# A change to a kernel

A Trainium2 kernel in raw Bass. Each change is traced through the code before it is run; then its result is given, and at the end why.

## The inputs

From the reference program:

~~~python
kernel_name = 'mk_seq_postln_d2_jaxref_r8_158de6'
~~~

The reference program's inputs, by name, type and shape:

~~~text
L0_attn_x: float32 [2, 1024, 128]
L0_attn_W_attn: float32 [128, 384]
L0_attn_b_attn: float32 [384]
L0_attn_W_proj: float32 [128, 128]
L0_attn_b_proj: float32 [128]
L0_attn_score_gain: float32 []
L0_ffn_gate_w: float32 [16, 128]
L0_ffn_Wg: float32 [16, 512, 128]
L0_ffn_Wu: float32 [16, 512, 128]
L0_ffn_Wd: float32 [16, 128, 512]
L0_ffn_Sg: float32 [256, 128]
L0_ffn_Su: float32 [256, 128]
L0_ffn_Sd: float32 [128, 256]
L1_attn_W_dq: float32 [128, 32]
L1_attn_W_uq: float32 [32, 128]
L1_attn_W_dkv: float32 [128, 32]
L1_attn_W_uk: float32 [32, 128]
L1_attn_W_uv: float32 [32, 128]
L1_attn_W_o: float32 [128, 128]
L1_ffn_Wg: float32 [128, 8]
L1_ffn_W1: float32 [8, 128, 256]
L1_ffn_W3: float32 [8, 128, 256]
L1_ffn_W2: float32 [8, 256, 128]
~~~

## The kernel

This version passes the check below. Parts that the changes do not touch are left out, as marked.

~~~python
from contextlib import ExitStack
import concourse.bass as bass
from concourse import mybir
F32 = mybir.dt.float32
BF16 = mybir.dt.bfloat16
F16 = mybir.dt.float16
I32 = mybir.dt.int32
U32 = mybir.dt.uint32
ALU = mybir.AluOpType
ACT = mybir.ActivationFunctionType
AX = mybir.AxisListType
P = 128
B = 2
T = 1024
NT = B * T // P
KT = T // P
H = 16
D = P // H
HQ = 4
NQ = B * H // HQ
BANK = 512
# ... lines 22 to 24 left out
EPS_LN = 1e-5
# ... lines 26 to 78 left out
E0 = 16
# ... lines 80 to 85 left out
E1 = 8
TOP = 2
# ... lines 88 to 91 left out
CH = B * T // BANK
CT = BANK // P
# ... lines 94 to 103 left out
XR = P + 2 * E1
LT = (TOP * T + E1 * (P - 1)) // P
NL = B * LT
# ... lines 107 to 111 left out
def build(nc, a, out):
    with ExitStack() as whole:
        def sem(name):
            return whole.enter_context(nc.semaphore(name))
        def dram(name, shape, dt):
            return nc.dram_tensor(name, shape, dt, kind="Internal").ap()
        def sb(name, shape, dt, scope=whole):
            return scope.enter_context(nc.sbuf_tensor(name, shape, dt))
# ... lines 120 to 127 left out
        tail_ps = whole.enter_context(nc.psum_tensor("tail_ps", [P, T], F32))
        acc_ps = whole.enter_context(nc.psum_tensor("acc_ps", [P, T], F32))
        slots = [*causal_ps, tail_ps]
        banks = [t[:, h * BANK:(h + 1) * BANK] for t in (causal_ps[0], causal_ps[1], tail_ps, acc_ps)
                 for h in range(2)]
        X = sb("X", [P, NT, XR], F32)
        XT = sb("XT", [P, NT * P], F32)
        Y = sb("Y", [P, KT, B * P], F32)
        ident = sb("ident", [P, P], F32)
        Z = sb("Z", [P, NT, P], F32)
        stats = sb("stats", [P, NT, 6], F32)
        mean_var = sb("mean_var", [P, NT, 2], F32)
        spread_sb = sb("spread_sb", [P, 2, NT], F32)
        eps_ln = sb("eps_ln", [P, 1], F32)
        w_proj = sb("w_proj", [P, P], F32)
        w_o = sb("w_o", [P, P], F32)
# ... lines 144 to 153 left out
        ones1 = sb("ones1", [P, 1], F32)
# ... lines 155 to 159 left out
        gate1 = sb("gate1", [P, E1], F32)
        gate_c = sb("gate_c", [P, E1], F32)
        w_o_t = sb("w_o_t", [P, P], F32)
        w_o_gate = sb("w_o_gate", [P, E1], F32)
        x_gate = sb("x_gate", [P, NT, E1], F32)
# ... lines 165 to 197 left out
        dve_chain = sem("dve_chain")
# ... lines 199 to 202 left out
        raw_sb = sem("raw_sb")
# ... lines 204 to 241 left out
        S = sb("S", [P, NT, E0], F32, M)
# ... lines 243 to 308 left out
        F = ExitStack()
        GG = sb("GG", [P, NT, E1], F32, F)
# ... lines 311 to 316 stand in the diff
        GW = sb("GW", [P, NT, E1], F32, F)
        counts = sb("counts", [TE, B], F32, F)
        padded_i = sb("padded_i", [E1, 2, B], I32, F)
        padded = sb("padded", [E1, B], F32, F)
        picked_at = sb("picked_at", [P, TOP, TE], F32, F)
        slot_f = sb("slot_f", [P, TOP * KT], F32, F)
        to_slot = sb("to_slot", [P, B, TOP * KT], I32, F)
        begun = sb("begun", [P, LT, E1], F32, F)
        expert_1 = sb("expert_1", [P, LT], F32, F)
        expert_i = sb("expert_i", [P, NL], I32, F)
        is_expert = sb("is_expert", [P, B, LT, E1], F32, F)
# ... lines 328 to 330 left out
        chosen = sb("chosen", [P, 2, LT, E1], F32, F)
        w_slot = sb("w_slot", [P, B, 2, LT], F32, F)
        to_row = sb("to_row", [P, NL], I32, F)
        SR1 = sb("SR1", [P, LT, XR], F32, F)
        SR = [SR0, SR1]
# ... lines 336 to 342 left out
        ln_var = sem("ln_var")
        ln_std = sem("ln_std")
        ln_rec = sem("ln_rec")
        ln_stat = sem("ln_stat")
        ln_x = sem("ln_x")
# ... lines 348 to 381 left out
        weights = [sem(f"weights{k}") for k in range(4)]
# ... lines 383 to 388 left out
        out_sb = sem("out_sb")
# ... lines 390 to 416 left out
        f_max = sem("f_max")
        f_exp = sem("f_exp")
        f_sel = sem("f_sel")
        f_step_ps = sem("f_step_ps")
        f_step_sb = sem("f_step_sb")
        f_slots = sem("f_slots")
        f_rows = sem("f_rows")
        late_masked = sem("late_masked")
        f_experts = sem("f_experts")
        f_sent = [sem(f"f_sent{b}") for b in range(B)]
        f_weighed = sem("f_weighed")
# ... lines 428 to 452 left out
        def _(sp):
# ... lines 454 to 557 left out
            for b in range(B):
# ... lines 559 to 561 left out
                sp.dma_start(rows[:, :, P + E1:XR], pad_to[:, b * LT:(b + 1) * LT, :]).then_inc(zeros_out, 16)
# ... lines 563 to 579 left out
            for b in range(B):
                sp.wait_ge(f_sent[b], 16 * KT * TOP)
                if b == 1:
                    sp.wait_ge(exp_done, HQ * NS * NQ)
                sp.dma_start(SR[b][:, 0:CT, :], sorted_rows[b][0:CT * P, :].rearrange("(j p) w -> p j w", p=P)
                             ).then_inc(weights[b], 16)
                for m in range(2):
                    first, upto = (CT, LT // 2) if m == 0 else (LT // 2, LT)
                    sp.dma_start(SR[b][:, first:upto, :],
                                 sorted_rows[b][first * P:upto * P, :].rearrange("(j p) w -> p j w", p=P)
                                 ).then_inc(weights[2 + b], 16)
            for b in range(B):
                sp.wait_ge(scattered[b], 16 * (NH * E0 // 2 + LT))
                for n in range(b * CH // B, (b + 1) * CH // B):
                    for c, z in enumerate((Z, Z_two)):
                        first = c * B * T + n * BANK
                        sp.dma_start(z[:, n * CT:(n + 1) * CT, :],
# ... lines 597 to 603 stand in the diff
        @block.tensor
        def _(pe):
            pe.wait_ge(w_qk_in, 16)
# ... lines 607 to 874 left out
            def turn_rows(b):
                for n in range(b * CH // B, (b + 1) * CH // B):
                    pe.wait_ge(ln_x, CH + n + 1)
# ... lines 878 to 886 left out
            def values(b, dst):
                for i in range(KT):
# ... lines 889 to 894 stand in the diff
            latent_of(0)
            for m in range(2):
# ... lines 897 to 900 left out
            queries_or_keys(1, 0, acc_ps)
            pe.wait_ge(rest_done, 2 * REP * B + 2)
# ... lines 903 to 908 stand in the diff
                for i, k0, w in MAX_JOBS[c][1]:
                    diag = k0 + w == (i + 1) * P
# ... lines 911 to 929 left out
            def turn_max(g, slot=tail_ps):
                pe.wait_ge(mx_ready, g + 1)
                pe.transpose(slot[0:HQ * KT, 0:P], mxt[:, :, :], ident[:, :]).then_inc(mx_full, 1)
# ... lines 933 to 962 left out
            def turn_exp(g, slot=tail_ps):
                pe.wait_ge(e_out, g + 1)
                for i in range(KT):
                    mm = pe.transpose(slot[:, i * P:(i + 1) * P], Esb[:, i * P:(i + 1) * P], ident[:, :])
                mm.then_inc(e_turned, 1)
# ... lines 968 to 982 left out
            for g in range(2):
                pe.wait_ge(max_in[g], 16 * STACK_DMAS)
                for i in range(len(MAX)):
                    if (g, i) == (0, 2):
                        pe.wait_ge(raw_sb, 2)
# ... lines 988 to 1005 stand in the diff
                    first_job(g, i)
            pe.wait_ge(first_max, 2 * len(MAX))
            def turn_half(b, banks_of):
                for n, bank in zip(range(b * CH // B, (b + 1) * CH // B), banks_of):
                    turn_y(1, n, bank)
            def project_one(n, bank):
                pe.wait_ge(yt_sb, CH + n + 1)
                for i in range(CT):
                    mm = pe.matmul(banks[bank][:, i * P:(i + 1) * P], YT[:, n % 2, i * P:(i + 1) * P], w_o[:, :],
                                   start=True, stop=True)
                mm.then_inc(out_full, 1)
            def route_half(b, bank):
                pe.wait_ge(yt_sb, CH + (b + 1) * CH // B)
                for i in range(KT):
                    mm = pe.matmul(banks[bank][:, i * E1:(i + 1) * E1],
                                   YT[:, i // CT, i % CT * P:(i % CT + 1) * P], w_o_gate[:, :], start=True, stop=True)
                mm.then_inc(f_logits, 1)
            def count_half(b, bank):
                pe.wait_ge(masks_ready, 5)
                pe.wait_ge(f_sel, b + 1)
# ... lines 1026 to 1036 stand in the diff
                pe.matmul(at, lower_t[:, :], sel[:, b * KT:(b + 1) * KT, :].rearrange("p t e -> p (t e)"),
                          start=True, stop=False)
                pe.matmul(at, counts[:, b:b + 1].broadcast_to([TE, P]), tile_before[:, :], start=False, stop=False)
                pe.matmul(at, padded[:, b:b + 1].broadcast_to([E1, P]), expert_before[:, :], start=False, stop=True
                          ).then_inc(f_step_ps, 1)
            def exp_quad(g, k, par, with_max, first=False, turn_maxima=True, beside=None):
                pe.wait_ge(exp_in[par], 16 * (STACK_DMAS + 1) * (k + 1))
                if with_max:
                    pe.wait_ge(max_in[par], 16 * STACK_DMAS * (k + 2))
                for hh in range(2):
                    run_all(exp_scores(g, par, 0, hh))
                if first:
                    turn_max(1, acc_ps)
                    pe.wait_ge(m_sb, 2)
                else:
                    if turn_maxima:
                        turn_max(g + 1)
                    run_all(exp_sums(g - 1, 1 - par, NS - 1))
                run_all(exp_scores(g, par, 0, 2))
                if not first:
                    pe.wait_ge(m_sb, g + 2 if turn_maxima else NQ)
                    at_least(pe, e_normed, g - 1)
                    if not turn_maxima:
                        pe.wait_ge(f_slots, 1)
                        pe.wait_ge(f_experts, 1)
                        pe.wait_ge(z_sb, CH + CH // B)
                    turn_exp(g - 1)
                run_all(exp_scores(g, par, 0, 3))
                for s in range(1, NS):
                    jobs = [cut for hh in range(HQ) for cut in exp_scores(g, par, s, hh)]
                    jobs = jobs[:2] + spread(jobs[2:], exp_sums(g, par, s - 1))
                    run_all(among(jobs, max_part(g + 2, par, s)) if with_max else
                            among(jobs, beside[s]) if beside else jobs)
            exp_quad(0, 0, 0, True, first=True)
            exp_quad(1, 0, 1, True)
            with pe.Fori(1, NQ // 2 - 1) as j:
                exp_quad(2 * j, j, 0, True)
                exp_quad(2 * j + 1, j, 1, True)
            def turn_first_half():
                pe.wait_ge(e_normed, NQ - 2)
                turn_half(0, (4, 5))
            def project_second():
                pe.wait_ge(z_sb, CH + 1)
# ... lines 1080 to 1087 stand in the diff
                    pe.wait_ge(weights[2 + b], 16 * (3 * E0 // 4 + 2))
                if i == 0:
                    pe.wait_ge(weights[b], 16 * (3 * E0 // 4 + 1))
                    pe.wait_ge(f_slots, b + 1)
                pe.wait_ge(xt_sb, 2 * CH + NG * b + i)
                for k, j in enumerate(GROUPS[i]):
                    mm = pe.transpose(banks[5][:, k * P:(k + 1) * P], SR[b][:, j, 0:P], ident[:, :])
# ... lines 1095 to 1118 left out
            run_all(exp_sums(NQ - 1, 1, NS - 1))
            def project_third():
                project_one(2, 7)
# ... lines 1122 to 1135 stand in the diff
                        pe.wait_ge(f_experts, b + 1)
                        turn_sorted(b, 0)
# ... lines 1138 to 1145 stand in the diff
        def _(act):
            def rests(layer, b, n, m):
                return 2 * REP * b + 2 * n + m + 1 if layer == 0 else 2 * REP * B + 2 * (REP - 1) * b + 2 * (n - 1) + m + 1
# ... lines 1149 to 1182 left out
            def evacuate(g, half):
                act.wait_ge(step_summed, NS * (g + 1) - 1 + half)
# ... lines 1185 to 1220 left out
            def deviation(layer, n):
                act.wait_ge(ln_var, CH * layer + n + 1)
                act.activation(spread_sb[:, 0, n * CT:(n + 1) * CT], mean_var[:, n * CT:(n + 1) * CT, 1], ACT.Sqrt,
                               bias=eps_ln[:, 0:1]).then_inc(ln_std, 1)
# ... lines 1225 to 1274 left out
            for m in range(2):
                act.wait_ge(proj_full, 2 * (B + 1) + m + 1)
                act.activation(projE[:, 2 + m, :], (acc_ps, causal_ps[1])[m][:, :], ACT.Copy).then_inc(raw_sb, 1)
            act.wait_ge(v_full, 2 * B)
            act.activation(Y[:, :, P:2 * P], tail_ps[:, :].rearrange("p (i c) -> p i c", c=P), ACT.Copy).then_inc(v_sb, 1)
            for n in range(REP):
                for m, parts in enumerate((q_parts, k_parts)):
                    if n:
                        act.wait_ge(rest_done, rests(1, 1, n, m))
                    else:
                        act.wait_ge(raw_sb, m + 1)
# ... lines 1286 to 1290 left out
            def exps_of(g, par, s, hh):
# ... lines 1292 to 1295 left out
                act.activation(EX[:, rp, hh, 0:width], causal_ps[hh % 2][:, 0:width], ACT.Exp,
                               scale=float(D) ** -0.5).then_inc(exp_done, 1)
            def exp_evacuate(g):
# ... lines 1299 to 1311 stand in the diff
                        exps_of(g, par, s, hh)
                        if (s, hh) == (0, 1) and not first:
                            exp_evacuate(g - 1)
                        for after in beside:
                            if after[0] == (s, hh):
                                after[1]()
            exp_quad(0, 0, first=True)
            exp_quad(1, 1)
# ... lines 1320 to 1326 stand in the diff
                at_least(act, f_hid, q - 1)
                act.activation(act_f[:, q % 2, :], banks[q % 2][:, 0:F1], ACT.Silu).then_inc(f_act, 1)
            def copy_hidden(q):
                act.wait_ge(f_hid_turned, q + 1)
# ... lines 1331 to 1337 stand in the diff
                if q < NL:
                    silu(q)
                if q:
                    copy_hidden(q - 1)
            for n in range(CH):
                deviation(3, n)
        @block.vector
        def _(dve):
            chained = [0]
            def link(ins):
                ins.then_inc(dve_chain, 1)
                chained[0] += 1
                dve.wait_ge(dve_chain, chained[0])
# ... lines 1351 to 1361 left out
            def take_rests(layer, b, rests, values=None):
                for n in range(REP - 1):
                    for m in range(2):
# ... lines 1365 to 1367 left out
                        dve.tensor_tensor(rest, src, pt[:, m, n, :],
                                          ALU.subtract).then_inc(rest_done, 1)
            for b in range(B):
                q, k = proj[:, 2 * b, :], proj[:, 2 * b + 1, :]
                dve.wait_ge(proj_full, 2 * b + 1)
                dve.tensor_scalar(q, causal_ps[0][:, :], b_cols[:, 0:1], gain_sign[:, :],
                                  ALU.add, ALU.mult).then_inc(rest_done, 1)
# ... lines 1375 to 1386 left out
            def take_corr():
                dve.wait_ge(corr_full, B)
                for b in range(B):
                    ins = dve.tensor_copy(corr[:, b * (NQ // B):(b + 1) * (NQ // B), 0:KT - 1, :],
# ... lines 1391 to 1424 left out
            def normalise(g, par, n):
# ... lines 1426 to 1431 left out
                if n == 1:
                    ins = dve.scalar_tensor_tensor(sums, raised[:, :, :, D + 1], 2.0, sums, ALU.mult, ALU.add)
                elif n == 2:
                    ins = dve.tensor_scalar(z, sums, 1.0 / T, 1e-6, ALU.mult, ALU.add)
                elif n == 3:
                    ins = dve.tensor_scalar(z, z, gain_inv[:, 0:1], None, ALU.mult)
                elif n == 4:
                    ins = dve.tensor_tensor(z2, z, z, ALU.mult)
                elif n == 5:
                    ins = dve.tensor_tensor(z4, z2, z2, ALU.mult)
                elif n == 6:
                    ins = dve.scalar_tensor_tensor(den, z4, 1e-6, raised[:, :, :, D], ALU.mult, ALU.add)
                elif n == 7:
                    ins = dve.reciprocal(w, den)
                else:
                    dve.tensor_tensor(y_of(g), raised[:, :, :, 0:D],
                                      w.unsqueeze(3).broadcast_to([P, KT, HQ, D]), ALU.mult).then_inc(normed, 1)
                    return
                ins.then_inc(norm_step, 1)
# ... lines 1451 to 1468 left out
            def residual(layer, n, bank):
# ... lines 1470 to 1472 left out
                dve.tensor_tensor(Z[:, n * CT:(n + 1) * CT, :], X[:, n * CT:(n + 1) * CT, 0:P],
                                  banks[bank].rearrange("p (i d) -> p i d", d=P), ALU.add).then_inc(z_sb, 1)
                dve.wait_ge(z_sb, CH * layer + n + 1)
            def moments(layer, n):
                for i in range(n * CT, (n + 1) * CT):
                    dve.bn_stats(stats[:, i, :], Z[:, i, :]).then_inc(ln_stat, 1)
                for i in range(n * CT, (n + 1) * CT):
                    dve.wait_ge(ln_stat, NT * layer + i + 1)
                    ins = dve.bn_aggr(mean_var[:, i, :], stats[:, i, :])
                ins.then_inc(ln_var, 1)
# ... lines 1483 to 1489 stand in the diff
                ins.then_inc(ln_x, 1)
            def layer_norm(layer, ready):
                for n in range(CH + 1):
# ... lines 1493 to 1495 left out
                    if n > 0:
                        standardise(layer, n - 1)
# ... lines 1498 to 1502 left out
            dve.tensor_tensor(S[:, :, :], got, row1[:, :].unsqueeze(2).broadcast_to([P, NT, E0]),
                              ALU.subtract).then_inc(row_max, 1)
# ... lines 1505 to 1507 left out
            dve.tensor_tensor(S[:, :, :], S[:, :, :], row3[:, :].unsqueeze(2).broadcast_to([P, NT, E0]),
                              ALU.mult).then_inc(probs, 1)
# ... lines 1510 to 1516 left out
            def search_round(r, between=None):
                for c in range(1, 4):
                    ins = dve.tensor_scalar(over[:, 2 * P * (c - 1):2 * P * c], sc_all, cand[:, c:c + 1].bitcast(F32), 0.0,
                                            ALU.is_ge, ALU.add, accum_out=count[:, c:c + 1])
                ins.then_inc(counted, 1)
                dve.tensor_scalar(two_bits[:, :], two_bits[:, :], 2, None, ALU.logical_shift_right).then_inc(search, 1)
# ... lines 1523 to 1525 left out
                dve.scalar_tensor_tensor(reached[:, :], banks[0][:, 0:4], CAP - 0.5, cand[:, :].bitcast(F32),
                                         ALU.is_ge, ALU.mult).then_inc(search, 1)
                dve.wait_ge(search, 4 * r + 2)
                dve.tensor_reduce(thr[:, :].bitcast(F32), reached[:, :], AX.X, ALU.max).then_inc(search, 1)
# ... lines 1530 to 1570 left out
            half = NT // 2 * E0
# ... lines 1572 to 1578 left out
            for q in range(2):
# ... lines 1580 to 1582 left out
                for h in range(NH):
                    ins = dve.tensor_tensor(turned_l[:, q, h, :, :], own_hi[:, :, :],
# ... lines 1585 to 1598 left out
            def hidden(j, k):
                for m in range(I0 // P):
# ... lines 1601 to 1603 left out
                    dve.tensor_tensor(hid_e[:, k % 2, m, :], act_e[:, m, :], banks[2 + m][:, CAP:2 * CAP],
                                      ALU.mult).then_inc(hid_done, 1)
            def weigh(j, k):
# ... lines 1607 to 1609 left out
                for h in range(NH):
                    ins = dve.tensor_scalar(out_e[:, k, h, :], banks[6 + k % 2][:, h * P:(h + 1) * P],
                                            w_tok[:, k, h:h + 1], None, ALU.mult)
                ins.then_inc(out_sb, 1)
# ... lines 1614 to 1624 left out
            take_tokens(0, 0)
            four_experts(0, first=True)
            with dve.Fori(1, E0 // 4 - 1) as j:
# ... lines 1628 to 1633 stand in the diff
                dve.tensor_tensor(Z[:, chunk, :], Z[:, chunk, :], Z_odd[:, chunk, :], ALU.add).then_inc(z_summed, 1)
                dve.wait_ge(z_summed, n + 1)
            for b in range(B):
# ... lines 1637 to 1640 left out
                for n in chunks:
                    standardise(1, n)
# ... lines 1643 to 1646 left out
            def row_max_of(g, par, n):
                half = n % 2
# ... lines 1649 to 1651 left out
            def parts_of_max(g, par):
# ... lines 1653 to 1664 left out
                def then(n, ins):
                    ins.then_inc(m_chain, 1)
# ... lines 1667 to 1672 left out
            def exp_normalise(g):
                got = (acc_ps if isinstance(g, int) and g == NQ - 1 else tail_ps)[:, :].rearrange(
# ... lines 1675 to 1677 left out
                dve.reciprocal(d3, got[:, :, :, D]).then_inc(e_chain, 1)
                dve.wait_ge(e_chain, g + 1)
                dve.tensor_tensor(y_of(g), got[:, :, :, 0:D],
                                  d3.unsqueeze(3).broadcast_to([P, KT, HQ, D]), ALU.mult).then_inc(e_normed, 1)
            for i in range(2 * len(MAX)):
# ... lines 1683 to 1697 stand in the diff
            parts_of_max(1, 1)
            def max_quad(k, par, first=False):
# ... lines 1700 to 1712 left out
            def gate_logits(b, bank):
                tiles = slice(b * KT, (b + 1) * KT)
                dve.wait_ge(f_logits, b + 1)
                link(dve.tensor_tensor(GG[:, tiles, :], banks[bank][:, 0:TE].rearrange("p (i e) -> p i e", e=E1),
                                       x_gate[:, tiles, :], ALU.add))
            def gate_ranks(b):
                tiles = slice(b * KT, (b + 1) * KT)
                mine = GG[:, tiles, :].unsqueeze(3).broadcast_to([P, KT, E1, E1])
# ... lines 1721 to 1763 stand in the diff
                dve.tensor_copy(padded[:, b:b + 1], padded_i[:, 1, b:b + 1]).then_inc(f_step_sb, 1)
# ... lines 1765 to 1771 stand in the diff
                link(ins)
                link(dve.tensor_reduce(slot_f[:, :], picked_at[:, :, :].rearrange("p c (t e) -> p (c t) e", e=E1),
                                       AX.X, ALU.add))
                dve.tensor_copy(to_slot[:, b, :], slot_f[:, :]).then_inc(f_slots, 1)
                link(dve.tensor_tensor(begun[:, :, :], tile_start[:, :].unsqueeze(2).broadcast_to([P, LT, E1]),
                                       banks[bank][:, P + TE:P + TE + E1].unsqueeze(1).broadcast_to([P, LT, E1]), ALU.is_ge))
                link(dve.tensor_reduce(expert_1[:, :], begun[:, :, :], AX.X, ALU.add))
                dve.tensor_tensor(is_expert[:, b, :, :], expert_1[:, :].unsqueeze(2).broadcast_to([P, LT, E1]),
# ... lines 1780 to 1796 stand in the diff
                if s >= 2:
                    past = s - 2
                    dve.wait_ge(f_up, LT * (past // NG) + GROUPS[past % NG][-1] + 1)
# ... lines 1800 to 1806 left out
            def weigh_out(q):
                dve.wait_ge(f_y, q + 1)
                dve.wait_ge(f_weighed, q // LT + 1)
                dve.tensor_scalar(y_out[:, q, :], banks[4][:, 0:P], w_slot[:, q // LT, 0, q % LT:q % LT + 1], None, ALU.mult).then_inc(f_out, 1)
            def add_both(n):
                chunk = slice(n * CT, (n + 1) * CT)
                dve.wait_ge(z_in[n], 16 * (2 + TOP))
                link(dve.tensor_tensor(Z[:, chunk, :], Z[:, chunk, :], X[:, chunk, 0:P], ALU.add))
                dve.tensor_tensor(Z[:, chunk, :], Z[:, chunk, :], Z_two[:, chunk, :], ALU.add).then_inc(z_summed, 1)
                dve.wait_ge(z_summed, CH + n + 1)
                moments(3, n)
            def hide_late(s, hh):
                dve.wait_ge(exp_done, HQ * NS * (NQ - 1) + HQ * s + hh + 1)
                for _, at, _ in pieces(s)[0]:
                    diag = EX[:, (1 + s) % 2, hh, at:at + P]
                    ins = dve.tensor_tensor(diag, diag, mask_f[:, :], ALU.min)
                ins.then_inc(late_masked, 1)
# ... lines 1824 to 1826 left out
            gate_logits(0, 4)
            gate_ranks(0)
# ... lines 1829 to 1841 stand in the diff
                    if (s, hh) == (0, 2):
                        exp_normalise(NQ - 2)
                    hide_late(s, hh)
            def sum_second(n):
# ... lines 1846 to 1855 stand in the diff
                if q < NL:
# ... lines 1857 to 1863 stand in the diff
                if q > 1:
                    weigh_out(q - 2)
            for b in range(B):
                chunks = range(b * CH // B, (b + 1) * CH // B)
# ... lines 1868 to 1874 stand in the diff
            pool.affine_select(out=ident[:, :], in_=ident[:, :], compare_op=ALU.is_equal, fill=0.0, base=0,
                               pattern=[[-1, P]], channel_multiplier=1).then_inc(consts, 1)
# ... lines 1877 to 1892 left out
            def quad(g, par, last=False):
                for s in range(NS):
# ... lines 1895 to 1904 left out
                    for n, (_, at, width) in enumerate(pieces(s)[0]):
                        cols = slice(at, at + (width if n else P))
                        pool.wait_ge(masked, n_masks + n + 1)
                        ins = pool.tensor_tensor(R4[:, rp, :, cols], R4[:, rp, :, cols], R4[:, rp, :, cols], ALU.mult)
                    ins.then_inc(fourth_pool, 1)
# ... lines 1910 to 1940 left out
            def make(ins):
                ins.then_inc(pool_chain, 1)
                made[0] += 1
                pool.wait_ge(pool_chain, made[0])
# ... lines 1945 to 2034 left out
            for n in range(REP - 1):
                for m in range(2):
                    rest = projE[:, 2 + m, :]
                    pool.wait_ge(part_done, 2 * REP * (B + 1) + 2 * n + m + 1)
                    pool.tensor_tensor(rest, rest, pt[:, m, n, :], ALU.subtract).then_inc(rest_done, 1)
            def hide_later(g, par, take=True):
                for s in range(NS):
                    for hh in range(HQ):
                        pool.wait_ge(exp_done, HQ * NS * g + HQ * s + hh + 1)
                        pool.tensor_tensor(pacer[:, par, s, hh:hh + 1], eps_ln[:, :], eps_ln[:, :], ALU.add)
                        for _, at, _ in pieces(s)[0]:
                            diag = EX[:, (par + s) % 2, hh, at:at + P]
                            ins = pool.affine_select(out=diag, in_=diag, compare_op=ALU.is_ge, fill=0.0, base=0,
                                                     pattern=[[1, P]], channel_multiplier=-1)
                        ins.then_inc(exp_masked, 1)
# ... lines 2050 to 2059 left out
            make(pool.memset(mask_f[:, :], 3.0e38))
            make(pool.affine_select(out=mask_f[:, :], in_=mask_f[:, :], compare_op=ALU.is_ge, fill=0.0, base=0,
                                    pattern=[[1, P]], channel_multiplier=-1))
            make(pool.memset(lower[:, :, :], 1.0))
# ... lines 2064 to 2079 stand in the diff
                                        ).then_inc(scattered[q // LT], 16)
def _column_major(a):
    return a.reshape(a.shape[0], -1, HQ, D).transpose(0, 1, 3, 2).reshape(a.shape[0], -1)
# ... lines 2083 to 2124 left out
~~~

## The check

Each version is built for the chip and then run in the instruction-level simulator with its race detector on. The run must end, and the outputs must be finite and agree with the reference within bounds. A version can fail by a data race, a semaphore race, a deadlock, NaN or inf, wrong values, a read of memory that it has not written, or a refusal by the build. The simulator fills memory that was never written with NaN and refuses most reads of bytes that still belong to an earlier tile.

## Change 1, to the kernel above

~~~diff
--- before.py
+++ after.py
@@ -311,6 +311,9 @@
         rowF = sb("rowF", [P, 3, NT], F32, F)
         cmp_a = sb("cmp_a", [P, KT, E1, E1], F32, F)
         cmp_b = sb("cmp_b", [P, KT, E1, E1], F32, F)
+        sgn = sb("sgn", [P, KT, E1], F32, F)
+        shift = sb("shift", [P, NT], F32, F)
+        root = sb("root", [P, 3, KT], F32, F)
         lower = sb("lower", [P, E1, E1], F32, F)
         rankF = sb("rankF", [P, NT, E1], F32, F)
         sel = sb("sel", [P, NT, E1], F32, F)
@@ -597,7 +600,7 @@
                                      y_rows[first:first + BANK, :].rearrange("(i p) d -> p i d", p=P)
                                      ).then_inc(z_in[n], 16)
             for n in range(CH):
-                sp.wait_ge(ln_x, 3 * CH + n + 1)
+                sp.wait_ge(ln_x, 2 * CH + n + 1)
                 sp.dma_start(out[n * BANK:(n + 1) * BANK, :].rearrange("(i p) d -> p i d", p=P),
                              X[:, n * CT:(n + 1) * CT, 0:P]).then_inc(finish, 16)
             sp.wait_ge(finish, 16 * CH)
@@ -889,6 +892,13 @@
                     mm = pe.matmul(dst[:, i * P:(i + 1) * P], latent[DC:2 * DC, b * T + i * P:b * T + (i + 1) * P],
                                    w_up[DC:2 * DC, 1, :], start=True, stop=True)
                 mm.then_inc(v_full, 1)
+            pe.wait_ge(out_sb, E0)
+            pe.transpose(banks[5][:, 0:P], w_o[:, :], ident[:, :])
+            pe.matmul(banks[5][:, P:P + E1], ones1[:, 0:1].broadcast_to([P, P]), gate1[:, :],
+                      start=True, stop=True).then_inc(f_step_ps, 1)
+            pe.wait_ge(f_step_sb, 1)
+            pe.matmul(banks[5][:, 2 * P:2 * P + E1], w_o_t[:, :], gate_c[:, :], start=True, stop=True).then_inc(f_step_ps, 1)
+            pe.wait_ge(f_step_sb, 2)
             pe.wait_ge(z_in[0], 16 * 2)
             hold(11, 0)
             turn_rows(0)
@@ -903,6 +913,11 @@
             queries_or_keys(1, 1, causal_ps[1])
             pe.wait_ge(v_sb, B + 1)
             values(1, tail_ps)
+            pe.wait_ge(raw_sb, 1)
+            for t in range(NT):
+                mm = pe.matmul(banks[7][:, t * E1:(t + 1) * E1], XT[:, t * P:(t + 1) * P], gate_c[:, :],
+                               start=True, stop=True)
+            mm.then_inc(f_step_ps, 1)
             def row_scores(slot, par, n):
                 hh, c = MAX[n]
                 at = 0
@@ -988,18 +1003,7 @@
                     if (g, i) == (0, 4):
                         pe.wait_ge(v_sb, 2 * B)
                     if (g, i) == (0, 6):
-                        pe.transpose(banks[7][:, 0:P], w_o[:, :], ident[:, :])
-                        pe.matmul(banks[7][:, P:P + E1], ones1[:, 0:1].broadcast_to([P, P]), gate1[:, :],
-                                  start=True, stop=True).then_inc(f_step_ps, 1)
-                    if (g, i) == (0, 16):
-                        pe.wait_ge(f_step_sb, 1)
-                        pe.matmul(banks[7][:, 2 * P:2 * P + E1], w_o_t[:, :], gate_c[:, :], start=True, stop=True)
-                        for t in range(NT):
-                            mm = pe.matmul(banks[7][:, 3 * P + t * E1:3 * P + (t + 1) * E1], XT[:, t * P:(t + 1) * P],
-                                           gate_c[:, :], start=True, stop=True)
-                        mm.then_inc(f_step_ps, 1)
-                    if (g, i) == (1, 10):
-                        pe.wait_ge(f_step_sb, 2)
+                        pe.wait_ge(f_step_sb, 3)
                     if (g, i) >= (1, 10):
                         pe.matmul(banks[7], identb[:, :], identb[:, :].unsqueeze(1).broadcast_to([P, CT, P]),
                                   start=True, stop=True)
@@ -1026,11 +1030,11 @@
                 pe.matmul(banks[bank][0:TE, TE:TE + 1], sel[:, b * KT:(b + 1) * KT, :].rearrange("p t e -> p (t e)"),
                           ones1[:, :], start=True, stop=True).then_inc(f_step_ps, 1)
             def total_experts(b, bank):
-                pe.wait_ge(f_step_sb, 2 + 2 * b + 1)
+                pe.wait_ge(f_step_sb, 3 + 2 * b + 1)
                 pe.matmul(banks[bank][0:E1, TE + 8:TE + 9], of_expert[:, :], counts[:, b:b + 1], start=True, stop=True
                           ).then_inc(f_step_ps, 1)
             def place(b, bank):
-                pe.wait_ge(f_step_sb, 2 + 2 * b + 2)
+                pe.wait_ge(f_step_sb, 3 + 2 * b + 2)
                 at = banks[bank][:, P:P + TE]
                 pe.matmul(banks[bank][:, P + TE:P + TE + E1], padded[:, b:b + 1].broadcast_to([E1, P]),
                           expert_before[:, 0:E1], start=True, stop=True)
@@ -1080,8 +1084,8 @@
                 project_one(1, 5)
             exp_quad(NQ - 2, NQ // 2 - 1, 0, False, beside=[
                 [], [(0, turn_first_half), (0, lambda: route_half(0, 4)), (0, lambda: project_one(0, 5))],
-                [(0, lambda: count_half(0, 4)), (0, project_second)], [(0, lambda: total_experts(0, 4))],
-                [(0, lambda: place(0, 4))]])
+                [(0, lambda: count_half(0, 4)), (0, lambda: total_experts(0, 4)), (0, project_second)],
+                [(0, lambda: place(0, 4))], []])
             exp_quad(NQ - 1, NQ // 2 - 1, 1, False, turn_maxima=False)
             def turn_sorted(b, i):
                 if i == 1:
@@ -1122,14 +1126,17 @@
             def project_fourth():
                 pe.wait_ge(z_sb, CH + 3)
                 project_one(3, 7)
-            second_half = {0: [lambda: turn_exp(NQ - 1, acc_ps)], 1: [lambda: turn_half(1, (6, 7))],
-                           2: [lambda: route_half(1, 6), project_third], 4: [lambda: count_half(1, 6), project_fourth],
-                           5: [lambda: total_experts(1, 6)], 6: [lambda: place(1, 6)]}
+            second_half = {(1, 0): [lambda: turn_exp(NQ - 1, acc_ps)], (1, 1): [lambda: turn_half(1, (6, 7))],
+                           (2, 1): [lambda: route_half(1, 6), project_third],
+                           (3, 2): [lambda: count_half(1, 6), project_fourth],
+                           (4, 2): [lambda: total_experts(1, 6)], (5, 2): [lambda: place(1, 6)]}
+            def between(q, k):
+                for step in second_half.get((q, k), ()):
+                    step()
             pe.wait_ge(w2_in, 16 * (7 + 4))
             expert_of = {}
             for q in range(NL + 2):
-                for step in second_half.get(q, ()):
-                    step()
+                between(q, 0)
                 if q < NL:
                     b, j = divmod(q, LT)
                     if j == 0:
@@ -1138,8 +1145,10 @@
                     if j % CT == 2 and j // CT + 1 < NG:
                         turn_sorted(b, j // CT + 1)
                     expert_of[q] = up(q)
+                between(q, 1)
                 if 0 < q <= NL:
                     turn_hidden(q - 1)
+                between(q, 2)
                 if q > 1:
                     down(q - 2, expert_of.pop(q - 2))
         @block.scalar
@@ -1299,13 +1308,16 @@
                 act.wait_ge(exp_summed, NS * (g + 1))
                 at_least(act, e_turned, g)
                 act.activation(Esb[:, :], acc_ps[:, :], ACT.Copy).then_inc(e_out, 1)
-            def gate_exps(b):
+            def gate_tanh(b):
+                tiles = slice(b * KT, (b + 1) * KT)
                 act.wait_ge(f_max, b + 1)
-                half = GG[:, b * KT:(b + 1) * KT, :]
-                act.activation(half, half, ACT.Exp).then_inc(f_exp, 1)
-            def deviations(b):
-                for n in range(b * CH // B, (b + 1) * CH // B):
-                    deviation(2, n)
+                act.activation(rowF[:, 2, tiles], rowF[:, 1, tiles], ACT.Tanh, scale=0.5).then_inc(f_exp, 1)
+            def standardise_rows(n):
+                act.wait_ge(ln_rec, 2 * CH + B)
+                for i in range(n * CT, (n + 1) * CT):
+                    ins = act.activation(X[:, i, 0:P], Z[:, i, :], ACT.Identity, bias=shift[:, i:i + 1],
+                                         scale=spread_sb[:, 1, i:i + 1])
+                ins.then_inc(f_rows, 1)
             def exp_quad(g, par, first=False, beside=()):
                 for s in range(NS):
                     for hh in range(HQ):
@@ -1320,7 +1332,7 @@
             with act.Fori(1, NQ // 2 - 1) as j:
                 exp_quad(2 * j, 0)
                 exp_quad(2 * j + 1, 1)
-            exp_quad(NQ - 2, 0, beside=[((3, 3), lambda: deviations(0)), ((4, 1), lambda: gate_exps(0))])
+            exp_quad(NQ - 2, 0, beside=[((4, 0), lambda: gate_tanh(0))])
             exp_quad(NQ - 1, 1)
             def silu(q):
                 act.wait_ge(f_up, q + 1)
@@ -1331,7 +1343,7 @@
                 at_least(act, f_y, q - 1)
                 act.activation(hid_t[:, q % 2, :], banks[2 + q % 2][:, 0:F1], ACT.Copy).then_inc(f_ht, 1)
             second_half = {0: [lambda: exp_evacuate(NQ - 1)], 1: [lambda: copy_yt(1, 2, 6), lambda: copy_yt(1, 3, 7)],
-                           7: [lambda: deviations(1), lambda: gate_exps(1)]}
+                           6: [lambda: gate_tanh(1), lambda: standardise_rows(2)], 7: [lambda: standardise_rows(3)]}
             for q in range(NL + 1):
                 for step in second_half.get(q, ()):
                     step()
@@ -1483,7 +1495,7 @@
             def standardise(layer, n):
                 dve.wait_ge(ln_std, CH * layer + n + 1)
                 dve.reciprocal(spread_sb[:, 1, n * CT:(n + 1) * CT], spread_sb[:, 0, n * CT:(n + 1) * CT]).then_inc(ln_rec, 1)
-                dve.wait_ge(ln_rec, CH * layer + n + 1)
+                dve.wait_ge(ln_rec, CH * layer + n + 1 + (B if layer == 2 else 0))
                 for i in range(n * CT, (n + 1) * CT):
                     ins = dve.tensor_scalar(X[:, i, 0:P], Z[:, i, :], mean_var[:, i, 0:1], spread_sb[:, 1, i:i + 1],
                                             ALU.subtract, ALU.mult)
@@ -1628,6 +1640,12 @@
                 four_experts(j)
             four_experts(E0 // 4 - 1, last=True)
             weigh(E0 // 4 - 1, 3)
+            dve.wait_ge(f_step_ps, 1)
+            dve.tensor_copy(w_o_t[:, :], banks[5][:, 0:P])
+            dve.scalar_tensor_tensor(gate_c[:, :], banks[5][:, P:P + E1], -1.0 / P, gate1[:, :], ALU.mult, ALU.add
+                                     ).then_inc(f_step_sb, 1)
+            dve.wait_ge(f_step_ps, 2)
+            dve.tensor_copy(w_o_gate[:, :], banks[5][:, 2 * P:2 * P + E1]).then_inc(f_step_sb, 1)
             def both_rows(n):
                 dve.wait_ge(z_in[n], 16 * 2)
                 chunk = slice(n * CT, (n + 1) * CT)
@@ -1683,15 +1701,9 @@
                 g, n = divmod(i, len(MAX))
                 dve.wait_ge(first_full, i + 1)
                 maxima(g, n, banks[i % 6], dve.tensor_reduce, ALU.max, negate=True).then_inc(first_max, 1)
-                if i == 10:
-                    dve.wait_ge(f_step_ps, 1)
-                    dve.tensor_copy(w_o_t[:, :], banks[7][:, 0:P])
-                    dve.scalar_tensor_tensor(gate_c[:, :], banks[7][:, P:P + E1], -1.0 / P, gate1[:, :], ALU.mult, ALU.add
-                                             ).then_inc(f_step_sb, 1)
-                if i == 24:
-                    dve.wait_ge(f_step_ps, 2)
-                    dve.tensor_copy(w_o_gate[:, :], banks[7][:, 2 * P:2 * P + E1])
-                    dve.tensor_copy(x_gate[:, :, :], banks[7][:, 3 * P:3 * P + NT * E1].rearrange("p (t e) -> p t e", e=E1)
+                if i == 3:
+                    dve.wait_ge(f_step_ps, 3)
+                    dve.tensor_copy(x_gate[:, :, :], banks[7][:, 0:NT * E1].rearrange("p (t e) -> p t e", e=E1)
                                     ).then_inc(f_step_sb, 1)
                 if i == len(MAX) + FIRST_TURN - 1:
                     parts_of_max(0, 0)
@@ -1721,43 +1733,52 @@
                 other = GG[:, tiles, :].unsqueeze(2).broadcast_to([P, KT, E1, E1])
                 low = lower[:, :, :].unsqueeze(1).broadcast_to([P, KT, E1, E1])
                 dve.wait_ge(masks_ready, 7)
-                dve.tensor_tensor(cmp_a[:, :, :, :], other, mine, ALU.is_gt)
-                link(dve.tensor_tensor(cmp_b[:, :, :, :], other, mine, ALU.is_equal))
-                link(dve.tensor_tensor(cmp_b[:, :, :, :], cmp_b[:, :, :, :], low, ALU.mult))
-                link(dve.tensor_tensor(cmp_a[:, :, :, :], cmp_a[:, :, :, :], cmp_b[:, :, :, :], ALU.add))
-                link(dve.tensor_reduce(rankF[:, tiles, :], cmp_a[:, :, :, :], AX.X, ALU.add))
+                link(dve.tensor_tensor(cmp_a[:, :, :, :], other, mine, ALU.subtract))
+                link(dve.scalar_tensor_tensor(cmp_b[:, :, :, :], cmp_a[:, :, :, :], 0.0, low, ALU.is_equal, ALU.mult))
+                link(dve.scalar_tensor_tensor(cmp_b[:, :, :, :], cmp_a[:, :, :, :], 0.0, cmp_b[:, :, :, :],
+                                              ALU.is_gt, ALU.add))
+                link(dve.tensor_reduce(rankF[:, tiles, :], cmp_b[:, :, :, :], AX.X, ALU.add))
                 dve.tensor_scalar(sel[:, tiles, :], rankF[:, tiles, :], TOP - 0.5, None, ALU.is_lt).then_inc(f_sel, 1)
-            def gate_softmax(b):
+            def gate_gap(b):
                 tiles = slice(b * KT, (b + 1) * KT)
-                link(dve.tensor_reduce(rowF[:, 0, tiles], GG[:, tiles, :], AX.X, ALU.max))
-                link(dve.tensor_tensor(GG[:, tiles, :], GG[:, tiles, :],
-                                       rowF[:, 0, tiles].unsqueeze(2).broadcast_to([P, KT, E1]), ALU.subtract))
-                dve.wait_ge(ln_rec, 2 * CH + (b + 1) * CH // B)
-                dve.tensor_tensor(GG[:, tiles, :], GG[:, tiles, :],
-                                  spread_sb[:, 1, tiles].unsqueeze(2).broadcast_to([P, KT, E1]), ALU.mult
-                                  ).then_inc(f_max, 1)
+                link(dve.tensor_scalar(sgn[:, :, :], rankF[:, tiles, :], 0.0, None, ALU.is_equal))
+                link(dve.scalar_tensor_tensor(sgn[:, :, :], rankF[:, tiles, :], 1.0, sgn[:, :, :], ALU.is_equal, ALU.subtract))
+                link(dve.tensor_tensor(GW[:, tiles, :], sgn[:, :, :], GG[:, tiles, :], ALU.mult))
+                link(dve.tensor_reduce(rowF[:, 0, tiles], GW[:, tiles, :], AX.X, ALU.add))
+            def reciprocal_roots(b):
+                tiles = slice(b * KT, (b + 1) * KT)
+                v, y, t = root[:, 0, :], spread_sb[:, 1, tiles], root[:, 2, :]
+                link(dve.tensor_scalar(v, mean_var[:, tiles, 1], EPS_LN, None, ALU.add))
+                link(dve.tensor_scalar(t.bitcast(I32), v.bitcast(I32), 1, None, ALU.logical_shift_right))
+                link(dve.tensor_scalar(y.bitcast(I32), t.bitcast(I32), -1.0, float(0x5f3759df), ALU.mult, ALU.add))
+                for _ in range(3):
+                    link(dve.tensor_tensor(t, y, y, ALU.mult))
+                    link(dve.scalar_tensor_tensor(t, t, -0.5, v, ALU.mult, ALU.mult))
+                    link(dve.scalar_tensor_tensor(y, t, 1.5, y, ALU.add, ALU.mult))
+            def gate_scale(b):
+                tiles = slice(b * KT, (b + 1) * KT)
+                dve.tensor_tensor(rowF[:, 1, tiles], rowF[:, 0, tiles], spread_sb[:, 1, tiles], ALU.mult).then_inc(f_max, 1)
+                dve.scalar_tensor_tensor(shift[:, tiles], mean_var[:, tiles, 0], -1.0, spread_sb[:, 1, tiles],
+                                         ALU.mult, ALU.mult).then_inc(ln_rec, 1)
+            def standardise_half(b):
+                for i in range(b * KT, (b + 1) * KT):
+                    dve.tensor_scalar(X[:, i, 0:P], Z[:, i, :], mean_var[:, i, 0:1], spread_sb[:, 1, i:i + 1],
+                                      ALU.subtract, ALU.mult)
             def gate_weights(b):
                 tiles = slice(b * KT, (b + 1) * KT)
                 dve.wait_ge(masks_ready, 5)
                 dve.scalar_tensor_tensor(X[:, tiles, P + E1:XR], rankF[:, tiles, :], float(B * T),
                                          tok_f[:, tiles].unsqueeze(2).broadcast_to([P, KT, E1]), ALU.mult, ALU.add)
                 dve.wait_ge(f_exp, b + 1)
-                link(dve.tensor_reduce(rowF[:, 1, tiles], GG[:, tiles, :], AX.X, ALU.add))
-                link(dve.reciprocal(rowF[:, 2, tiles], rowF[:, 1, tiles]))
-                link(dve.tensor_tensor(GG[:, tiles, :], GG[:, tiles, :],
+                link(dve.tensor_tensor(GW[:, tiles, :], sgn[:, :, :],
                                        rowF[:, 2, tiles].unsqueeze(2).broadcast_to([P, KT, E1]), ALU.mult))
-                link(dve.scalar_tensor_tensor(GW[:, tiles, :], rankF[:, tiles, :], TOP - 0.5, GG[:, tiles, :],
-                                              ALU.is_lt, ALU.mult))
-                link(dve.tensor_reduce(rowF[:, 0, tiles], GW[:, tiles, :], AX.X, ALU.add))
-                link(dve.reciprocal(rowF[:, 1, tiles], rowF[:, 0, tiles]))
-                dve.tensor_tensor(X[:, tiles, P:P + E1], GW[:, tiles, :],
-                                  rowF[:, 1, tiles].unsqueeze(2).broadcast_to([P, KT, E1]), ALU.mult
-                                  ).then_inc(f_rows, 1)
+                link(dve.tensor_tensor(GW[:, tiles, :], GW[:, tiles, :], sel[:, tiles, :], ALU.add))
+                dve.tensor_scalar(X[:, tiles, P:P + E1], GW[:, tiles, :], 0.5, None, ALU.mult).then_inc(f_rows, 1)
             def take_counts(b, bank):
-                dve.wait_ge(f_step_ps, 2 + 3 * b + 1)
+                dve.wait_ge(f_step_ps, 3 + 3 * b + 1)
                 dve.tensor_copy(counts[:, b:b + 1], banks[bank][0:TE, TE:TE + 1]).then_inc(f_step_sb, 1)
             def pad_experts(b, bank):
-                dve.wait_ge(f_step_ps, 2 + 3 * b + 2)
+                dve.wait_ge(f_step_ps, 3 + 3 * b + 2)
                 link(dve.tensor_scalar(padded_i[:, 0, b:b + 1], banks[bank][0:E1, TE + 8:TE + 9], float(P - 1), None,
                                        ALU.add))
                 link(dve.tensor_scalar(padded_i[:, 1, b:b + 1], padded_i[:, 0, b:b + 1], -P, None, ALU.bitwise_and))
@@ -1765,7 +1786,7 @@
             def take_slots(b, bank):
                 tiles = slice(b * KT, (b + 1) * KT)
                 ranks = rankF[:, tiles, :].rearrange("p t e -> p (t e)")
-                dve.wait_ge(f_step_ps, 2 + 3 * b + 3)
+                dve.wait_ge(f_step_ps, 3 + 3 * b + 3)
                 for c in range(TOP):
                     ins = dve.scalar_tensor_tensor(picked_at[:, c, :], ranks, float(c), banks[bank][:, P:P + TE],
                                                    ALU.is_equal, ALU.mult)
@@ -1780,17 +1801,6 @@
                                   from_one[:, :].unsqueeze(1).broadcast_to([P, LT, E1]), ALU.is_equal)
                 dve.tensor_scalar(expert_i[:, b * LT:(b + 1) * LT], expert_1[:, :], -1.0, None, ALU.add
                                   ).then_inc(f_experts, 1)
-            def weigh_slots(b):
-                some = slice(b * LT, (b + 1) * LT)
-                dve.wait_ge(weights[b], 16 * (3 * E0 // 4 + 1))
-                dve.wait_ge(weights[2 + b], 16 * (3 * E0 // 4 + 2))
-                dve.wait_ge(f_experts, b + 1)
-                for c in range(2):
-                    ins = dve.tensor_tensor(chosen[:, c, :, :], SR[b][:, :, P + c * E1:P + (c + 1) * E1],
-                                            is_expert[:, b, :, :], ALU.mult)
-                link(ins)
-                link(dve.tensor_reduce(w_slot[:, b, :, :], chosen[:, :, :, :], AX.X, ALU.add))
-                dve.tensor_copy(to_row[:, some], w_slot[:, b, 1, :]).then_inc(f_weighed, 1)
             def take_sorted(b, i):
                 s = NG * b + i
                 dve.wait_ge(xt_full, 2 * CH + s + 1)
@@ -1829,13 +1839,14 @@
             residual(1, 0, 5)
             take_counts(0, 4)
             moments(2, 0)
+            pad_experts(0, 4)
+            gate_gap(0)
             residual(1, 1, 5)
             moments(2, 1)
-            pad_experts(0, 4)
-            standardise(2, 0)
-            standardise(2, 1)
-            gate_softmax(0)
+            reciprocal_roots(0)
+            gate_scale(0)
             take_slots(0, 4)
+            standardise_half(0)
             gate_weights(0)
             for s in range(NS):
                 for hh in range(HQ):
@@ -1846,10 +1857,10 @@
                 residual(1, n, 7)
                 moments(2, n)
             second_half = {0: [lambda: exp_normalise(NQ - 1)], 2: [lambda: gate_logits(1, 6), lambda: gate_ranks(1)],
-                           3: [lambda: sum_second(2)], 4: [lambda: take_counts(1, 6)],
-                           5: [lambda: sum_second(3), lambda: pad_experts(1, 6)], 6: [lambda: take_slots(1, 6)],
-                           7: [lambda: standardise(2, 2), lambda: standardise(2, 3), lambda: gate_softmax(1)],
-                           8: [lambda: gate_weights(1)]}
+                           3: [lambda: sum_second(2), lambda: take_counts(1, 6)],
+                           4: [lambda: sum_second(3), lambda: pad_experts(1, 6)],
+                           5: [lambda: gate_gap(1), lambda: reciprocal_roots(1), lambda: gate_scale(1)],
+                           6: [lambda: take_slots(1, 6)], 7: [lambda: gate_weights(1)]}
             for q in range(NL + 2):
                 for step in second_half.get(q, ()):
                     step()
@@ -1857,7 +1868,6 @@
                     b, j = divmod(q, LT)
                     if j == 0:
                         take_sorted(b, 0)
-                        weigh_slots(b)
                     if j % CT == 2 and j // CT + 1 < NG:
                         take_sorted(b, j // CT + 1)
                     hidden(q)
@@ -1868,7 +1878,7 @@
                 for n in chunks:
                     add_both(n)
                 for n in chunks:
-                    standardise(3, n)
+                    standardise(2, n)
         @block.gpsimd
         def _(pool):
             pool.wait_ge(consts, 1)
@@ -2064,16 +2074,32 @@
             pool.affine_select(out=lower[:, :, :], in_=lower[:, :, :], compare_op=ALU.is_gt, fill=0.0, base=0,
                                pattern=[[1, E1], [-1, E1]], channel_multiplier=0).then_inc(masks_ready, 1)
             hide_later(NQ - 2, 0)
+            def weigh_slots(b):
+                some = slice(b * LT, (b + 1) * LT)
+                pool.wait_ge(weights[b], 16 * (3 * E0 // 4 + 1))
+                pool.wait_ge(weights[2 + b], 16 * (3 * E0 // 4 + 2))
+                pool.wait_ge(f_experts, b + 1)
+                for c in range(2):
+                    make(pool.tensor_tensor(chosen[:, c, :, :], SR[b][:, :, P + c * E1:P + (c + 1) * E1],
+                                            is_expert[:, b, :, :], ALU.mult))
+                for e in range(1, E1):
+                    make(pool.tensor_tensor(chosen[:, :, :, 0], chosen[:, :, :, 0], chosen[:, :, :, e], ALU.add))
+                make(pool.tensor_copy(w_slot[:, b, :, :], chosen[:, :, :, 0]))
+                pool.tensor_copy(to_row[:, some], w_slot[:, b, 1, :]).then_inc(f_weighed, 1)
             pool.wait_ge(zeros_out, 16 * (1 + 2 * B))
             for b in range(B):
                 pool.wait_ge(f_slots, b + 1)
-                pool.wait_ge(f_rows, b + 1)
+                pool.wait_ge(f_rows, 4 if b else 1)
                 for t in range(KT):
                     for c in range(TOP):
                         pool.indirect_dma_start(out=sorted_rows[b], in_=X[:, b * KT + t, :], in_offset=None,
                                                 out_offset=bass.IndirectOffsetOnAxis(
                                                     ap=to_slot[:, b, c * KT + t:c * KT + t + 1].bitcast(U32), axis=0)).then_inc(f_sent[b], 16)
+                if b == 0:
+                    weigh_slots(0)
             for q in range(NL):
+                if q == 6:
+                    weigh_slots(1)
                 pool.wait_ge(f_out, q + 1)
                 pool.indirect_dma_start(out=y_rows, in_=y_out[:, q, :], in_offset=None,
                                         out_offset=bass.IndirectOffsetOnAxis(ap=to_row[:, q:q + 1].bitcast(U32), axis=0)
~~~

### Trace

1. The diff, hunk by hunk.
 - New SBUF tiles `sgn`, `shift`, `root`.
 - The output DMA waits on `ln_x` one layer lower.
 - The gate set-up moves to bank 5, before layer 1.
 - The `x_gate` matmuls move after `values(1, tail_ps)`, in bank 7. The job loop keeps only `f_step_sb` 3 at (0, 6).
 - The `f_step_*` constants go from 2 to 3.
 - `beside` is repacked, and the PE's second half is keyed by (q, k).
 - ACT gains `gate_tanh` and `standardise_rows` and loses `deviations`.
 - DVE gains `gate_gap`, `reciprocal_roots`, `gate_scale` and `standardise_half`; the softmax goes.
 - `weigh_slots` moves to Pool. `f_rows` gains ACT increments.

2. Space: 256 + 64 + 96 bytes a partition are added. The total cannot be formed from the printed lines, and the growth is small.

3. Does `ln_x` still count? Layers 0 and 1 give 8. `standardise(2, n)` now runs only at the end and gives 9 to 12. The sync queue waits for `2 * CH + n + 1`, which is 9 to 12. `ln_std` holds 8 after layer 1, because `deviations` is gone. `deviation(3, n)` gives 9 to 12, and `standardise(2, n)` waits for 9 to 12. `ln_rec` is 8, then 9 and 10 from `gate_scale`, then 11 to 14. The wait `CH * layer + n + 1 + B` is 11 to 14. These agree.

4. Gate set-up in bank 5. `pe.wait_ge(out_sb, E0)` needs all 16 `weigh` calls, and DVE reaches its `f_step_ps` 1 wait only after `weigh(E0 // 4 - 1, 3)`. PE increments 1; DVE copies and gives `f_step_sb` 1; PE then writes columns 2P onward and gives 2; DVE copies and gives 2; PE waits for 2. No PE write meets a DVE read in bank 5. The loads of `w_o` and `gate1` and their waits are in lines left out.

5. `x_gate`. Bank 7 is the upper half of `acc_ps`. `raw_sb` 1 is ACT's copy out of `acc_ps`, and PE waits for it. 16 tiles of 8 columns make 128, inside the bank. DVE copies at i = 3 after `f_step_ps` 3, needing only `first_full` 4, which PE has issued before (0, 6). First jobs use `banks[i % 6]`, so bank 7 stays untouched until (1, 10), after `f_step_sb` 3. That place is ordered.

6. Counts per half. For b = 0, count gives `f_step_ps` 4, total 5, place 6; `take_counts` gives `f_step_sb` 4 and `pad_experts` 5. For b = 1 they are 7, 8, 9 and 6, 7. The waits `3 + 3 * b + 1..3` and `3 + 2 * b + 1..2` match. `beside[4]` is now `[]`; `among` stands in left-out lines, so its treatment of an empty list is not shown.

7. Does the second half deadlock? PE (2, 1) routes after `up(2)`; DVE at q = 2 waits for that. PE (3, 2) counts after `turn_hidden(2)`, which needs `hidden(2)` from DVE q = 2. DVE at q = 3 does `sum_second(2)`, needing `project_third` from PE q = 2, then `take_counts`. `project_fourth` needs `z_sb` 7, from that `sum_second(2)`. Total at (4, 2) needs `f_step_sb` 6 from DVE q = 3, and DVE q = 4 waits for it. Place at (5, 2) needs 7 from DVE q = 4, and DVE takes slots at q = 6. ACT at q = 6 waits for `f_max` 2, which DVE gives at q = 5. No cycle appears.

8. The gate arithmetic. `sgn` is -1 at rank 0, +1 at rank 1, else 0. `rowF[:, 0]` becomes second minus first, and Tanh at scale 0.5 gives t = -tanh(gap/2). The weights are (sgn·t + sel)/2, so the first is (1 + tanh(gap/2))/2 and the second its complement. That is the softmax over two. The roots: the shift and subtraction on int32 views go through fp32, costing about 64 units of the bit pattern, and three Newton steps absorb that. The values are right if the operands arrive.

9. `f_rows`. Pool waits for 1 for b = 0. ACT increments only after `ln_rec` 10, issued by `gate_scale(1)`, which comes on DVE after `gate_weights(0)` has given the first. For b = 1 the value 4 needs all of the DVE pair and ACT pair. ACT writes `X` tiles 8 to 15, and `add_both` later reads them through the chain Pool scatter, `scattered[b]`, `z_in[n]`; Pool had waited for 4. That is ordered.

10. Pool's `weigh_slots`. All operands are SBUF; each step goes through `make`, so GPSIMD's own read-after-write is waited for. `to_row` is used by the scatter after `f_out`, which DVE gives after `f_weighed`. `weigh_slots(0)` precedes the b = 1 sends, so `weigh_out(0)` does not hang.

11. Does each removed wait have a replacement? The old path to `spread_sb` went DVE `bn_aggr`, `ln_var`, ACT `deviation`, `ln_std`, DVE `standardise`. So `mean_var` of layer 2 was known complete before DVE used it. ACT's leg is gone. The new reader is `link(dve.tensor_scalar(v, mean_var[:, tiles, 1], EPS_LN, None, ALU.add))`, and `reciprocal_roots` has no wait before it.

12. DVE's order for b = 0: `residual(1, 1, 5)`, `moments(2, 1)`, `reciprocal_roots(0)`. `moments(2, 1)` ends with `bn_aggr(mean_var[:, i, :], stats[:, i, :])` for i = 4 to 7, the last with `ins.then_inc(ln_var, 1)`, and nothing on DVE waits for `ln_var`. The waits inside are on `ln_stat`, met by the `bn_stats` instructions. The next instruction reads `mean_var[:, 0:8, 1]`, including tiles 4 to 7. Does DVE's order close it? The Trainium skill's Vector page says that the drain does not make a same-engine read-after-write safe and that a semaphore or an intervening instruction is needed. Here there is neither between tile 7's write and the read. The kernel waits on itself elsewhere: `ln_stat` before `bn_aggr`, `ln_rec` in `standardise`, `link` everywhere. The suspicion stands.

13. For b = 1 the pair is separated: after `moments(2, 3)` at q = 4 come `pad_experts` with links, `hidden` and `weigh_out`, then `gate_gap(1)` with links. Tiles 0 to 3 of b = 0 are likewise behind the links of `pad_experts(0, 4)` and `gate_gap(0)`. `sel`, read in `gate_weights`, is behind PE's counting chain. Only tiles 4 to 7 of the first half are open.

14. Weighing. The unguarded read of `mean_var` by `reciprocal_roots(0)` directly after `moments(2, 1)` holds on every schedule, since DVE's order is fixed. The unseen `among` with an empty list and unseen load waits are lesser doubts. The forecast is a data race on `mean_var`.

Verdict before the run: it fails with a data race (chance of passing: 10 in 100).

### Result

The version failed with a data race.

~~~text
RaceCondition: Single-core race (core 0)
READ(mean_var) without proper synchronization with prior op WRITE(mean_var) which is DVE instruction #1202, but this READ is only synchronized with DVE instructions through #1201.
Prior Instruction I-9979 : DVE BNStatsAggregate wait:S[ln_stat]>=37 out=[dt.float32@mean_var_set+8:[[32, 128], [1, 2]]] in=[dt.float32@stats_set+24:[[96, 128], [1, 6]]] 
Current Instruction I-9986 : DVE TensorScalarPtr out=[dt.float32@root_set:[[24, 128], [1, 8]]] in=[dt.float32@mean_var_set+1:[[32, 128], [2, 8]], 0.00001] op0=AluOpType.add reverse0=False op1=AluOpType.bypass reverse1=False apply_transpose=False is_tensor_scalar_addr=False is_scalar_tensor_tensor=False is_tensor_tensor_scan=False negate_second_output=False  update:S[dve_chain]++1
~~~

## Trying a fix

Steps 11 and 12 found this fault. Writer #1202 waits `ln_stat` 37, which is 2 * 16 + 4 + 1, and writes `mean_var` at +8: tile 4 in `moments(2, 1)`. Reader I-9986 takes eight variances from +1 in `reciprocal_roots(0)`, synchronized only through #1201. It needs a wait on `ln_var`.

~~~diff
--- before.py
+++ after.py
@@ -1749,4 +1749,5 @@
                 tiles = slice(b * KT, (b + 1) * KT)
                 v, y, t = root[:, 0, :], spread_sb[:, 1, tiles], root[:, 2, :]
+                dve.wait_ge(ln_var, 2 * CH + (b + 1) * CH // B)
                 link(dve.tensor_scalar(v, mean_var[:, tiles, 1], EPS_LN, None, ALU.add))
                 link(dve.tensor_scalar(t.bitcast(I32), v.bitcast(I32), 1, None, ALU.logical_shift_right))
~~~

`moments(2, 1)` raises `ln_var` to 10 and `moments(2, 3)` to 12, the counts the new wait asks for. Both calls precede their wait on DVE, so no deadlock arises, and `gate_scale` and `standardise_half` are covered too. All printed `ln_var` increments come from DVE in order, so no count becomes ambiguous. The remaining risk is a second fault hidden behind this one, in the Pool weighing, the ACT rows or the Newton roots; the printed waits there look complete. Chance of passing: 82 in 100.

The patched version deadlocked.

~~~text
DeadlockException: Deadlock detected!
simulate(): machine quiescent with 12 timeline(s) still parked — deadlock:
  Core 0: DVE waits for PE, PE waits for DVE.
  The program has branches, so an instruction said to be still to come may never run.
  Core 0: DVE is stuck at I-10099 (Reciprocal, kernel.py:1696): e_turned (Sem232) is 7 and must be >= 8. PE I-4439 (Matmult, kernel.py:981) would add 1, but comes 12 instructions after I-4416, where PE is stuck.
  Core 0: PE is stuck at I-4416 (TensorLoad, kernel.py:1105): xt_sb (Sem161) is 8 and must be >= 9. DVE I-10103 (TensorCopy, kernel.py:1812) would add 1, but comes 2 instructions after I-10099, where DVE is stuck; 11 more instructions would add to it.
  Core 0: SP is stuck at I-387 (EventSemaphore, just before kernel.py:587): f_sent1 (Sem246) is 0 and must be >= 256. PL I-12067 (DMACopy, kernel.py:2096) would add 16, but comes 2 ins
~~~

### A second try, on top of the first

The run shows the first fault gone and another, which it hid, exposed. DVE is stuck at I-10099, a `Reciprocal`: `exp_normalise(NQ - 1)` at q = 0 needs `e_turned` 8 and sees 7. PE I-4439 would give 8, but follows I-4416, where PE needs `xt_sb` 9. DVE gives that in `take_sorted(0, 0)`, after the `Reciprocal`. The change set this off by keying `turn_exp(NQ - 1, acc_ps)` at (1, 0), behind `up(0)`, while DVE kept its consumer at q = 0. The message breaks off in the Pool part; SP's wait on `f_sent1` is likely only a consequence. The repair must put the transposes before `up(0)`. Key (0, 0) does so without moving DVE's normalisation. The other (q, k) keys show no such reversal.

~~~diff
--- before.py
+++ after.py
@@ -1127,5 +1127,5 @@
                 pe.wait_ge(z_sb, CH + 3)
                 project_one(3, 7)
-            second_half = {(1, 0): [lambda: turn_exp(NQ - 1, acc_ps)], (1, 1): [lambda: turn_half(1, (6, 7))],
+            second_half = {(0, 0): [lambda: turn_exp(NQ - 1, acc_ps)], (1, 1): [lambda: turn_half(1, (6, 7))],
                            (2, 1): [lambda: route_half(1, 6), project_third],
                            (3, 2): [lambda: count_half(1, 6), project_fourth],
~~~

ACT evacuates the last group at its q = 0, so `turn_exp` at (0, 0) gives `e_turned` 8; DVE normalises and reaches `take_sorted(0, 0)`, which frees PE for `up(0)`. This is the order before the change, and no count or space moves. `turn_half` at (1, 1) then finds `e_normed` complete. The later keys trace without a cycle. The risk is a race or wrong value beyond the deadlock, in code not yet simulated, such as Pool's weighing. Chance of passing: 77 in 100.

The patched version passed the check.

The run confirms both lines together, in the simulator only and on no chip; the key was never run without the wait. They cure both faults, adding no other order, and give up the transposes' place behind `up(0)`. The second try counts Pool's weighing as not yet simulated. For the first half that is most likely false: the cut message seems to put Pool two instructions before a send of b = 1, and `weigh_slots(0)` comes before all of those. "The repair must put the transposes before `up(0)`" is too strong: `exp_normalise(NQ - 1)` behind `take_sorted(0, 0)` would likely also break the cycle.

## Why change 1 failed

The deciding rule is on the Trainium skill's Vector page: DVE order and its drain do not make a same-engine read-after-write safe. In the passing kernel `deviation` waited for `ln_var` and raised `ln_std`, and `standardise` waited for that before it used `mean_var`. The change dropped this leg for layer 2. Tile 7's value is read with no instruction between, so a chip could read it stale (not run).

The second fault is an order of events across two engines. A wait can be met only if the engine that raises the semaphore reaches that increment without first needing something that comes after the wait. In the kernel before the change, PE turned the last group at its q = 0, before `up(0)`, and DVE's `exp_normalise(NQ - 1)` at q = 0 found it. Step 7 followed the moved steps from `up(2)` on, and left out the one whose trip had changed from 0 to 1 while its consumer stayed.

The trace in hindsight. Steps 11 and 12 decided the first fault. The message names tile 4, step 12 stressed tile 7; all four are open, as step 13 says.

Step 7's "No cycle appears" is false: it skipped the key (1, 0), and the second run deadlocked there. The race had stopped the simulation before that point, so the verdict was right with only one of the two faults found. The waits of `up` and the first waits of `exp_normalise` are left out, but the swap of trips stands in printed lines: `turn_exp(NQ - 1, acc_ps)` moved from q = 0 to q = 1 on PE, and `exp_normalise(NQ - 1)` stayed at q = 0 on DVE.

Step 6's doubt about `beside[4]` being `[]` and step 4's unseen load waits rested on left-out lines; the pass of the patched version settles both for the simulator.

Two statements were wrong without changing the forecast. Step 8 sends the shift through fp32; the Trainium skill's page on DVE scalar operands and raw-bit mode says that logical shifts work on raw bits and are exact, so only the multiply and add on the int32 view round. Step 10's "each step goes through `make`" misses the last copy, into `to_row`, which raises `f_weighed` instead; its input is behind `make`, and the scatter that reads `to_row` is behind `f_out`.

To carry over. When a change removes another engine's step between a producer and a consumer on the Vector engine, check that a wait or an explicit drain still puts the consumer behind the producer's completion, the wait being on the producer's own semaphore, on that of a later Vector compute instruction, or through another engine that waited for the producer. When steps are moved between loop trips, compare each moved step's trip with the trip of its consumer on the other engine.
